# A change to a kernel

A Trainium2 kernel in raw Bass. Each change is traced through the code before it is run; then its result is given, and at the end why.

## The kernel

This version passes the check below. Parts that the changes do not touch are left out, as marked.

~~~python
from contextlib import ExitStack
import concourse.bass as bass
from concourse import mybir
FP32 = mybir.dt.float32
INT32 = mybir.dt.int32
INT16 = mybir.dt.int16
BF16 = mybir.dt.bfloat16
ALU = mybir.AluOpType
ACT = mybir.ActivationFunctionType
AX = mybir.AxisListType
P = 128
TILES = 8
SLOTS = 5
RING = 3
WIN = 72
SLIM = 40
SLIM_ROUNDS = 19
FAR = 2.0 ** 50
NEG = -1e30
SLOPE = 0.2
# ... lines 21 to 26 left out
def gnn(nc, x, src, dst, edge_attr, w0, att_src, att_dst, bias0, w_pre, b_pre, w1, b1, w2, b2, out):
    N, D = x.shape
    E = src.shape[0]
    GE = P * TILES
    GROUPS = -(-E // GE)
    ROUNDS = (GROUPS - 1) // SLOTS
    LAST = GROUPS - 1
    LAST_E = E - LAST * GE
    LAST_T = next(t for t in range(1, TILES + 1) if LAST_E % t == 0 and LAST_E // t <= P)
    assert LAST == ROUNDS * SLOTS and LAST_T == TILES // 2
    D1 = D + 1
# ... lines 38 to 43 left out
    NP = CHUNKS * CN
# ... lines 45 to 50 left out
    MB = 3
# ... lines 52 to 62 left out
    MAXW = -(-(N - 1) // SLIM)
    BITS = N.bit_length()
    ctx = ExitStack()
    with ctx:
        def sb(name, shape, dt=FP32):
            return ctx.enter_context(nc.sbuf_tensor(name, shape, dt))
        def sem(name):
            return ctx.enter_context(nc.semaphore(name))
# ... lines 71 to 74 left out
        iota = sb("iota", [P, NP], mybir.dt.int16)
        node = sb("node", [P, 2 * NP])
        adst, peak = node[:, 0:NP], node[:, NP:2 * NP]
        acc = sb("acc", [D1, NP])
        x1 = sb("x1", [P, NP // P, D2])
        src_i = sb("src_i", [P, SLOTS, TILES], INT32)
        src_last = sb("src_last", [P, LAST_T], INT32)
        src_next = sb("src_next", [P, SLOTS, TILES], INT32)
        dst_i = sb("dst_i", [P, SLOTS, TILES], INT32)
        rows = sb("rows", [P, SLOTS, TILES * D2])
# ... lines 85 to 94 stand in the diff
        fade = sb("fade", [D1, SLOTS, WIN])
        fade_x = sb("fade_x", [D1, WIN])
        onehot_x = sb("onehot_x", [P, TILES * WIN])
        no_node = sb("no_node", [P, TILES], INT32)
        far_dst = sb("far_dst", [P, SLOTS, TILES])
        ident = sb("ident", [P, P])
        ones = sb("ones", [P, P])
        zeros = sb("zeros", [P, P])
# ... lines 103 to 128 left out
        mv = sb("mv", [P, 1, 2 * CB])
        var = sb("var", [P, 2, CB])
        rstd = sb("rstd", [P, 1, CB])
        newton = sb("newton", [P, CB])
# ... lines 133 to 138 stand in the diff
        more = sb("more", [TG, 2, MAXW])
        extra = sb("extra", [TG, 2])
        line = sb("line", [1, 2, GROUPS])
        upto = sb("upto", [1, GROUPS])
        run = sb("run", [1, GROUPS])
        win_tab = sb("win_tab", [1, 3, GROUPS + 1], INT32)
# ... lines 145 to 170 left out
        pair = ctx.enter_context(nc.psum_tensor("pair", [P, 2, 512], FP32))
        bank = [ctx.enter_context(nc.psum_tensor(f"bank{i}", [P, 512], FP32)) if i not in (3, 4) else pair[:, i - 3, :]
# ... lines 173 to 225 left out
        class Edge:
            def __init__(self, n):
                self.src = sems(f"e{n}_src", SLOTS)
                self.dst = sems(f"e{n}_dst", SLOTS)
                self.attr = sems(f"e{n}_attr", SLOTS)
                self.rows = sems(f"e{n}_rows", SLOTS)
                self.free = sem(f"e{n}_free")
                self.pad = sem(f"e{n}_pad")
                self.acc = sem(f"e{n}_acc")
                self.v = sem(f"e{n}_v")
        class Top:
            def __init__(self, n):
                self.top = sem(f"{n}_top")
                self.topt = sem(f"{n}_topt")
                self.away = sem(f"{n}_away")
                self.diag = sem(f"{n}_diag")
                self.topb = sem(f"{n}_topb")
                self.score = sem(f"{n}_score")
                self.slope = sem(f"{n}_slope")
                self.given = sem(f"{n}_given")
                self.shift = sem(f"{n}_shift")
                self.newp = sem(f"{n}_newp")
                self.newpb = sem(f"{n}_newpb")
# ... lines 249 to 261 left out
        e0, e1 = Edge(0), Edge(1)
        t0, tx = Top("t0"), Top("tx")
        x0_acc, x1_acc = sem("x0_acc"), sem("x1_acc")
        x0_v, x1_v = sem("x0_v"), sem("x1_v")
        e0_far = sem("e0_far")
        e0_part = sem("e0_part")
        e0_score = sem("e0_score")
# ... lines 269 to 275 stand in the diff
        p_node, p_node2 = bank[6], bank[7]
        p_half, p_half2, p_half3 = (bank[6], bank[7]), (bank[5], bank[2]), (bank[0], bank[1])
        p_line = bank[7][0:1, 0:2 * GROUPS]
        p_begun = bank[7][0:2 * MCHUNKS, 2 * GROUPS:2 * GROUPS + TG]
        p_since = bank[7][0:1, 0:2 * MCHUNKS]
        p_acc1, px_acc1 = bank[6][0:D, MN:MN + WIN], bank[6][0:D, 0:WIN]
# ... lines 282 to 291 left out
        def tiles_of(g):
            return LAST_T if g is LAST else TILES
        def wide(t, w, n=TILES):
            return t[:, 0:n * w].rearrange("p (j n) -> p j n", j=n)
        def over_tiles(t, w, n=TILES):
            return t[:, None, :].broadcast_to([P, n, w])
        def over_window(t, w, n=TILES):
            return t[:, 0:n, None].broadcast_to([P, n, w])
        def by_half(t, w, n=TILES):
            return t[:, 0:n * w].rearrange("p (h j n) -> p h j n", j=TILES // 2, n=w)
# ... lines 302 to 305 left out
        def first(it):
            return isinstance(it, int) and it == 0
        def second(it):
            return isinstance(it, int) and it == 1
        def x_here(eng, c):
            for i, (a, b) in enumerate(parts):
                if a <= c < b:
                    eng.wait_ge(s_x[i], 16)
            if c == CHUNKS - 1:
                eng.wait_ge(s_x[-1], 16)
        def groups(eng, body, after_round=None, alone=0):
            def one(it, w, then):
                for u in range(SLOTS):
                    body(it * SLOTS + u, it, u, (w,) * (SLOTS - u) + (then,) * (u + 1))
                if after_round:
                    after_round(it)
            for it in range(alone):
                one(it, SLIM, SLIM)
            with eng.Fori(alone, SLIM_ROUNDS - 1) as it:
                one(it, SLIM, SLIM)
            one(SLIM_ROUNDS - 1, SLIM, WIN)
            with eng.Fori(SLIM_ROUNDS, ROUNDS - 1) as it:
# ... lines 328 to 333 stand in the diff
        def due_chunks(eng, k):
            return eng.value_load(due_tab[0:1, bass.ds(k, 1)], min_val=0, max_val=(MCHUNKS + 1) * DUE)
        def due(eng, k, body, packed=None):
            if packed is None:
                packed = due_chunks(eng, k)
            with eng.If((packed & (DUE - 1)) > 0):
                if eng not in due_regs:
                    due_regs[eng] = eng.alloc_register("due"), eng.alloc_register("chunk")
                n_reg, chunk_reg = due_regs[eng]
                eng.reg_alu(n_reg, packed, DUE - 1, ALU.bitwise_and)
                eng.reg_alu(chunk_reg, packed, DUE.bit_length() - 1, ALU.logical_shift_right)
                with eng.Fori(0, eng.snap(n_reg, min_val=0, max_val=MCHUNKS)):
                    body(eng.snap(chunk_reg, min_val=0, max_val=MCHUNKS - 1))
                    eng.reg_add(chunk_reg, chunk_reg, 1)
        def rest(eng, body, last, packed=None):
# ... lines 349 to 380 left out
        class Steps:
            def __init__(self, eng, s, base, most):
                self.eng, self.s, self.base, self.n, self.most = eng, s, base, 0, most
            def step(self, ins):
                self.n += 1
                assert self.n <= self.most
# ... lines 387 to 392 stand in the diff
            def done(self):
                assert self.n == self.most
        block = ctx.enter_context(nc.Block())
        @block.sync
        def _(sp):
            def indices(to, of, u, landed):
                sp.dma_start(to[:, u, :], of[u * GE:(u + 1) * GE].rearrange("(p j) -> p j", j=TILES)).then_inc(landed, 16)
# ... lines 400 to 413 left out
            for u in range(SLOTS):
                sp.wait_ge(e0.src[u], 16)
                sp.dma_start(src_next[:, u, :],
                             src[(SLOTS + u) * GE:(SLOTS + u + 1) * GE].rearrange("(p j) -> p j", j=TILES))\
                    .then_inc(e0.src[u], 16)
            sp.dma_start(w_prex[0:D, :], w_pre).then_inc(s_w, 16)
            sp.dma_start(w_prex[D:D1, :], b_pre.rearrange("(a d) -> a d", a=1)).then_inc(s_w, 16)
# ... lines 421 to 424 left out
            sp.dma_start(w0x[D:D1, 0:D], bias0.rearrange("(a d) -> a d", a=1)).then_inc(s_w, 16)
            sp.wait_ge(s_fill, 2)
            sp.dma_start(acc[D:D1, :].rearrange("o (a b) -> o a b", b=P), ones[0:NP // P, :]).then_inc(s_w, 16)
# ... lines 428 to 434 left out
                sp.wait_ge(a_row, CHUNKS)
                sp.dma_start(table0[(CHUNKS - 1) * CN:N, :], x1[0:LAST_N, (CHUNKS - 1) * CB, :]).then_inc(a_st, 16)
            def load_edges(e, attrs):
# ... lines 438 to 444 stand in the diff
                        sp.dma_start(dst_i[:, u, :], no_node[:, :]).then_inc(e.pad, 16)
                        sp.wait_ge(e.pad, 16)
                    elif attrs or not second(it):
                        sp.dma_start(src_i[0:m, u, 0:t], src[bass.ds(g * GE, n)].rearrange("(p j) -> p j", j=t))\
                            .then_inc(e.src[u], 16)
                    sp.dma_start(dst_i[0:m, u, 0:t], dst[bass.ds(g * GE, n)].rearrange("(p j) -> p j", j=t))\
                        .then_inc(e.dst[u], 16)
                    if attrs:
                        sp.dma_start(attr[0:m, u, 0:t * D],
                                     edge_attr[bass.ds(g * GE, n), :].rearrange("(p j) d -> p (j d)", j=t))\
                            .then_inc(e.attr[u], 16)
                return body
            def load_booked(g, u):
                cut = P * (TILES - 1)
                sp.wait_ge(e1.free, g + 1)
                sp.dma_start(src_i[:, u, 0:TILES - 1], src[bass.ds(g * GE, cut)].rearrange("(p j) -> p j", j=TILES - 1))\
                    .then_inc(e1.src[u], 16)
                sp.dma_start(dst_i[:, u, 0:TILES - 1], dst[bass.ds(g * GE, cut)].rearrange("(p j) -> p j", j=TILES - 1))\
                    .then_inc(e1.dst[u], 16)
                sp.dma_start(dst_i[:, u, TILES - 1:TILES], dst[bass.ds(g * GE + cut, P)].rearrange("(p j) -> p j", j=1))\
                    .then_inc(e1.dst[u], 16)
                sp.dma_start(attr[:, u, 0:(TILES - 1) * D],
                             edge_attr[bass.ds(g * GE, cut), :].rearrange("(p j) d -> p (j d)", j=TILES - 1))\
                    .then_inc(e1.attr[u], 16)
                sp.dma_start(attr[:, u, (TILES - 1) * D:TILES * D], edge_attr[bass.ds(g * GE + cut, P), :])\
                    .then_inc(e1.attr[u], 16)
            def load_booked_src(it):
                sp.wait_ge(g_src16, it + 1)
                for k in range(BOOKED):
                    at = ((it + (it is not ROUNDS - 1)) * SLOTS + k) * GE + P * (TILES - 1)
# ... lines 475 to 513 left out
            sp.wait_ge(e0.free, GROUPS + SLOTS)
# ... lines 515 to 520 left out
        def _(pool):
            pool.memset(ident[:, :], 0.0).then_inc(s_const, 1)
# ... lines 523 to 527 left out
            pool.iota(steps_i[:, 0, :], pattern=[[SLIM, MAXW]], base=SLIM, channel_multiplier=0)
            pool.iota(steps_i[:, 1, :], pattern=[[WIN, MAXW]], base=WIN, channel_multiplier=0).then_inc(s_const, 1)
            pool.iota(key_i[:, :], pattern=[[P, NB]], base=0, channel_multiplier=1)
            pool.iota(iota[:, 0:CN], pattern=[[1, CN]], base=0, channel_multiplier=0).then_inc(s_const, 1)
            pool.wait_ge(s_const, 4)
            def gather(e, table, width):
# ... lines 534 to 540 stand in the diff
                                .then_inc(e.rows[u], 16)
                        return
                    pool.wait_ge(e.src[u], 16 * (it + 1))
                    pool.sem_inc(g_go, 1)
                    if e is e0 and first(it):
# ... lines 546 to 569 left out
        def _(act):
# ... lines 571 to 590 left out
            def turned(c, u, r):
                act.wait_ge(a_t, c + 1)
                act.activation(acc[0:D, columns(c)], bank[6][0:D, :], ACT.Copy).then_inc(a_tc, 1)
            def columns0(c, u, r):
                act.wait_ge(a_col, c + 1)
                act.activation(adst[:, columns(c)], bank[u][:, :], ACT.Copy)
                act.activation(zcol[:, u, :], bank[3 + u][:, :], ACT.Copy, scale=SLOPE).then_inc(a_colc, 1)
            act.sem_inc(a_tc, 1)
            every_chunk((1, turned), (0, columns0))
            act_lo = [act.alloc_register(f"window{u}") for u in range(SLOTS)]
            def away(g, it, u, w):
                first = act.value_load(win_tab[0:1, 0, bass.ds(g, 1)], min_val=0, max_val=(MAXW + 1) << BITS)
                act.reg_alu(act_lo[u], first, (1 << BITS) - 1, ALU.bitwise_and)
                lo = act.snap(act_lo[u], min_val=0, max_val=N - 1)
# ... lines 605 to 612 stand in the diff
                lo = act.snap(act_lo[u], min_val=0, max_val=N - 1)
                act.wait_ge(t0.shift, g + 1)
                act.activation(p_dst[:, 0:w], adst[:, bass.ds(lo, w)], ACT.Copy)
                if first(it):
                    act.wait_ge(e0_score, g + 1)
# ... lines 618 to 648 stand in the diff
                act.activation(unused[:, k:k + 1], zeros[0:1, 0:1], f)
            def middle(c, blocks=MB):
                table_for(ACT.Tanh, 0)
                act.wait_ge(m_rden, c + 1)
                for b in range(blocks):
                    last = act.activation(rowu[:, 0, b * D:(b + 1) * D], p_node[:, b * D1:b * D1 + D], ACT.Tanh,
                                          scale=rden[:, 0, b:b + 1])
# ... lines 656 to 662 left out
                act.activation(colw[0:D, 0, 0:blocks * P], p_node2[0:D, 0:blocks * P], ACT.Copy).then_inc(m_colw, 1)
                act.wait_ge(m_colw, c + 1)
                act.activation(acc[0:D, nodes(c, blocks)], colw[0:D, 0, 0:blocks * P], ACT.Copy).then_inc(m_acc, 1)
# ... lines 666 to 677 left out
            def middle_last(c):
                table_for(ACT.Tanh, 0)
                for k, (a, b) in enumerate(HALVES):
                    act.wait_ge(m_rden, c + 1 + k)
                    for i in range(a, b):
                        last = act.activation(rowu[:, 0, i * D:(i + 1) * D],
                                              p_half[k][:, (i - a) * D1:(i - a) * D1 + D], ACT.Tanh,
                                              scale=rden[:, 0, i:i + 1])
# ... lines 686 to 689 left out
                for k, (a, b) in enumerate(HALVES):
                    act.wait_ge(m_x1t, c + 1 + k)
                    act.activation(colw[0:D, 0, cols((a, b))], p_half[k][0:D, 0:HALF * P], ACT.Copy).then_inc(m_colw, 1)
# ... lines 693 to 701 left out
                act.activation(acc[0:D, nodes(c, REST_B)], colw[0:D, 0, 0:REST_B * P], ACT.Copy).then_inc(m_acc, 1)
                act.activation(x1[:, bass.ds(c * MB, REST_B), 0:D], by_block(xs[:, 0, :]), ACT.Copy)
            act.sem_inc(t0.w, 1)
            act.sem_inc(m_st, 16)
            act.sem_inc(f_st, 16)
# ... lines 707 to 714 stand in the diff
            groups(act, weights, middle_due, alone=2)
            rest(act, middle, middle_last)
            def final(c, blocks=MB):
# ... lines 718 to 746 left out
            def feed(g, it, u):
                act.wait_ge(e1_msg, g + 1)
                act.wait_ge(e1.dst[u], loaded1(it, u))
                act.activation(p_dst1, dst_i[:, u, :], ACT.Copy)
                act.wait_ge(e1.attr[u], loaded1(it, u))
                act.activation(p_attr, attr[:, u, :], ACT.Copy).then_inc(e1_fed, 1)
# ... lines 753 to 758 left out
            def ahead(g, it, u, ws):
                if first(it):
                    if u == 0:
                        shorten_src(it)
                    for c in MARKED[u]:
                        act.wait_ge(h_in[min(c, ERA - 2)], 16 if c < ERA - 2 else 48)
                        act.activation(tab[:, piece(c), 0, :], h32[:, piece(c), :], ACT.Copy).then_inc(h_hi, 1)
                        act.wait_ge(h_rest, c + 1)
                        act.activation(tab[:, piece(c), 1, :], h32[:, piece(c), :], ACT.Copy).then_inc(h_mid, 1)
# ... lines 768 to 773 left out
            act.sem_inc(e1_msg, 1)
            act.sem_inc(g_src16, 1)
# ... lines 776 to 781 left out
        def _(pe):
# ... lines 783 to 785 left out
            pe.transpose(bank[7][0:D, 0:D], w0x[0:D, 0:D], ident[0:D, 0:D]).then_inc(s_prep, 1)
            pe.wait_ge(s_prepc, 1)
            pe.matmul(bank[7][0:D, 128:130], w0t[:, :], att[:, :], start=True, stop=True).then_inc(s_prep, 1)
            pe.wait_ge(s_prepc, 2)
            pe.matmul(bank[7][:, 256:256 + D], att_wide[:, :], w0t[:, :], start=True, stop=True).then_inc(s_prep, 1)
# ... lines 791 to 797 left out
            def by_column(c, u, r):
# ... lines 799 to 802 left out
                pe.matmul(bank[3 + u][:, :], w0both[:, :], xt, start=True, stop=True).then_inc(a_col, 1)
            def lines(c, u, r):
                if c == AT_LINES:
                    pe.wait_ge(s_tab0, 1)
                    for k, n in enumerate(TAB_G):
                        pe.matmul(p_line[:, k * SLIM_G:k * SLIM_G + n], low[:, k:k + 1], ident[0:TG, 0:n],
                                  start=True, stop=True)
                        pe.matmul(p_line[:, GROUPS + k * SLIM_G:GROUPS + k * SLIM_G + n], extra[:, k:k + 1],
                                  ident[0:TG, 0:n], start=True, stop=True)
                    pe.transpose(p_begun, begun[:, :, :].rearrange("p c k -> p (c k)"), ident[0:TG, 0:TG])\
                        .then_inc(s_line, 1)
                if c == AT_WINDOWS + 1:
                    pe.wait_ge(s_begun, 1)
                    pe.matmul(p_since, begun_col[:, :], ident[0:2 * MCHUNKS, 0:2 * MCHUNKS], start=True, stop=True)\
# ... lines 817 to 829 stand in the diff
                                     start=j == 0, stop=j == most - 1)
# ... lines 831 to 854 stand in the diff
                    last = pe.matmul(p_node[:, b * D1:(b + 1) * D1], colv[:, 0, b * P:(b + 1) * P], w0x[:, :],
                                     start=True, stop=True)
                last.then_inc(m_t, 1)
                pe.wait_ge(m_x1, c + 1)
                for b in range(blocks):
                    last = pe.transpose(p_node2[0:D, b * P:(b + 1) * P], xs[:, 0, b * D:(b + 1) * D], ident[:, :])
                last.then_inc(m_x1t, 1)
                pe.wait_ge(m_colw, c + 1)
                for b in range(blocks):
                    last = pe.matmul(p_node2[:, b * D:(b + 1) * D], colw[:, 0, b * P:(b + 1) * P], w_prex[:, :],
# ... lines 865 to 872 stand in the diff
            def middle_last(c):
                for k, (a, b) in enumerate(HALVES):
                    pe.wait_ge(m_col, c + 1 + k)
                    for i in range(a, b):
                        last = pe.matmul(p_half[k][:, (i - a) * D1:(i - a + 1) * D1], colv[:, 0, i * P:(i + 1) * P],
# ... lines 878 to 894 left out
            pe.matmul(p_acc1, zeros[:, 0:D], zeros[:, 0:WIN], start=True, stop=True).then_inc(e1.acc, 1)
# ... lines 896 to 923 left out
            def gather_sum(g, it, u, ws):
# ... lines 925 to 935 left out
                with pe.If(further > 0):
                    before = pe.value_load(win_tab[0:1, 2, bass.ds(g, 1)], min_val=0, max_val=GROUPS * MAXW)
# ... lines 938 to 948 left out
            def final_last(c):
                for k, half in enumerate(HALVES):
                    if k == 0:
                        pe.wait_ge(f_var, c + 1)
                    pe.matmul(p_half[k][0:D, 0:HALF * P], w1s[:, :],
                              acc[0:D, c * MN + half[0] * P:c * MN + half[1] * P], start=True, stop=True).then_inc(f_y1, 1)
# ... lines 955 to 966 left out
        def _(v):
            v.sem_inc(e0.free, SLOTS - 1)
            v.sem_inc(e1.free, SLOTS - 1)
            v.sem_inc(a_peak, RING)
# ... lines 971 to 981 left out
            v.memset(w0x[0:D, D:D1], 0.0).then_inc(s_fill, 1)
# ... lines 983 to 987 left out
            v.tensor_copy(w0t[:, :], bank[7][0:D, 0:D]).then_inc(s_prepc, 1)
            v.wait_ge(s_prep, 2)
            v.tensor_copy(w0att[:, :], bank[7][0:D, 128:130]).then_inc(s_prepc, 1)
# ... lines 991 to 994 left out
            v.tensor_copy(w0src[:, :], bank[7][:, 256:256 + D]).then_inc(s_prepc, 1)
            v.wait_ge(s_prepc, 3)
            def rows_made(c, u, r):
                x_here(v, c)
                chunk = x1[:, bass.ds(c * CB, CB), :]
                v.tensor_tensor(by_block(rowu[:, u, :]), chunk[:, :, 0:D],
# ... lines 1001 to 1007 stand in the diff
                    .then_inc(e0_part, 1)
                v.wait_ge(e0_part, u + 1)
                v.tensor_reduce(rows0(u, 0)[:, :, D1], spare, AX.X, ALU.add).then_inc(e0_score, 1)
            def spans():
# ... lines 1012 to 1014 left out
                v.tensor_reduce(high[:, :], dsts[:, :, :], AX.X, ALU.max).then_inc(s_v, 1)
                v.wait_ge(s_v, 1)
                v.tensor_tensor(high[:, :], high[:, :], low[:, :], ALU.subtract).then_inc(s_v, 1)
# ... lines 1018 to 1025 left out
                v.tensor_reduce(extra[:, :], more[:, :, :], AX.X, ALU.add).then_inc(s_tab0, 1)
            def peaks(c, u, r):
                v.wait_ge(a_colc, c + 1)
                v.tensor_tensor(peak[:, columns(c)], bank[3 + u][:, :], zcol[:, u, :], ALU.max).then_inc(a_peak, 1)
# ... lines 1030 to 1032 left out
            def windows_made():
# ... lines 1034 to 1039 left out
                v.tensor_tensor_scan(upto[:, :], run[:, :], line[:, 1, :], 0.0, ALU.mult, ALU.add).then_inc(s_v, 1)
                v.wait_ge(s_v, 5)
                v.tensor_tensor(win_tab[:, 2, 0:GROUPS], upto[:, :], line[:, 1, :], ALU.subtract).then_inc(s_tab, 1)
            def due_made():
                v.wait_ge(s_since, 1)
                v.wait_ge(s_const, 5)
                v.tensor_reduce(since[:, :], p_since.rearrange("p (c k) -> p c k", k=2), AX.X, ALU.max).then_inc(s_v, 1)
# ... lines 1047 to 1053 left out
                v.tensor_reduce(ready_n[:, 1:ROUNDS + 1], ready[:, :, :], AX.X, ALU.add).then_inc(s_v, 1)
                v.wait_ge(s_v, 8)
                v.scalar_tensor_tensor(due_tab[:, :], ready_n[:, 0:ROUNDS + 1], DUE - 1.0, ready_n[:, 1:ROUNDS + 2],
                                       ALU.mult, ALU.add).then_inc(s_tab, 1)
# ... lines 1058 to 1079 left out
            def window(u, name):
                if u == 0:
                    windows["before"] = v.snap(prev_reg, min_val=0, max_val=N - 1)
                    windows["now"] = v.snap(now_reg, min_val=0, max_val=(MAXW + 1) << BITS)
                now = windows["now"]
                lo_reg, further_reg = v.alloc_register(f"lo_{name}"), v.alloc_register(f"further_{name}")
                v.reg_alu(lo_reg, now, (1 << BITS) - 1, ALU.bitwise_and)
                v.reg_alu(further_reg, now, BITS, ALU.logical_shift_right)
# ... lines 1088 to 1147 stand in the diff
                    with v.Fori(0, further) as k:
                        v.wait_ge(t0.w, g + 2)
                        v.wait_ge(e0.free, g + SLOTS)
                        v.reg_add(at_reg, at_reg, w)
                        at = v.snap(at_reg, min_val=0, max_val=N - 1)
# ... lines 1153 to 1167 stand in the diff
                        v.wait_ge(x0_acc, nx + 1)
# ... lines 1169 to 1174 stand in the diff
            def normed(st, y, blocks, made, rooted, n, to, given):
                for b in range(blocks):
                    last = v.bn_stats(bst[:, b, :], y[:, b, :])
                st.link(last)
                v.sem_inc(s_mark, 1)
# ... lines 1180 to 1182 left out
                here = slice(0, blocks)
                v.tensor_scalar(var[:, 0, here], mv[:, 0, :].rearrange("p (b k) -> p b k", k=2)[:, here, 1], EPS, None,
                                ALU.add).then_inc(made, 1)
# ... lines 1186 to 1195 left out
                last.then_inc(given, 1)
            def middle(c, blocks=MB):
                st = Steps(v, m_v, c * 8, 8)
                v.tensor_copy(colv[:, 0, 0:blocks * P], acc[:, nodes(c, blocks)]).then_inc(m_col, 1)
# ... lines 1200 to 1212 left out
            def normed_last(st, y, made, rooted, n, to, given):
# ... lines 1214 to 1216 left out
                v.tensor_scalar(var[:, 0, :], mv[:, 0, :].rearrange("p (b k) -> p b k", k=2)[:, :, 1], EPS, None,
                                ALU.add).then_inc(made, 1)
# ... lines 1219 to 1223 left out
                for half in HALVES:
# ... lines 1225 to 1227 left out
                    last.then_inc(given, 1)
            def middle_last(c):
# ... lines 1230 to 1239 left out
                for k, (a, b) in enumerate(HALVES):
                    v.wait_ge(m_th, c + 1 + k)
                    st.link(v.tensor_tensor(y[:, a:b, :], y[:, a:b, :], x1[:, c * MB + a:c * MB + b, 0:D], ALU.add))
                    st.link(stats(y, (a, b)))
                normed_last(st, y, m_var, m_dev, c + 1, by_block(xs[:, 0, :]), m_x1)
                st.done()
            def middle_due(it):
# ... lines 1247 to 1259 stand in the diff
            v.memset(src_all[:, BOOKED * P:HC], 0).then_inc(h_zero, 1)
            v.wait_ge(m_acc, MCHUNKS + 1)
            v.sem_inc(g_done, 1)
            v.sem_inc(g_out, 1)
            v.sem_inc(f_var, 1)
# ... lines 1265 to 1274 left out
            def split_and_mark(it, c):
                v.wait_ge(h_hi, c + 1)
                v.tensor_tensor(h32[:, piece(c), :], h32[:, piece(c), :], tab[:, piece(c), 0, :], ALU.subtract).then_inc(h_rest, 1)
                marks(it, c)
                v.wait_ge(h_mid, c + 1)
                v.tensor_tensor(tab[:, piece(c), 2, :], h32[:, piece(c), :], tab[:, piece(c), 1, :], ALU.subtract).then_inc(h_tab, 1)
# ... lines 1281 to 1285 left out
            def marked(g, it, u, lo, w):
                v.wait_ge(e1_fed, g + 1)
                v.tensor_tensor(wide(onehot[:, u, :], w), over_window(p_dst1, w),
                                over_tiles(iota[:, bass.ds(lo, w)], w), ALU.is_equal).then_inc(e1_hot, 1)
            def multiplied(it, u, tiles):
                v.wait_ge(e1.rows[u], gathered1(it, u))
                return v.tensor_tensor(rows[:, u, 0:tiles * D], rows[:, u, 0:tiles * D], p_attr[:, 0:tiles * D], ALU.mult)
            def multiplied_fetched(it, u):
                v.wait_ge(g_out, it * 2 + (u > 0))
                at = slice((TILES - 1) * D, TILES * D)
                return v.tensor_tensor(rows[:, u, at], got[:, u, :], p_attr[:, at], ALU.mult)
            def added(g, prev, w):
                v.wait_ge(e1.acc, g + 1)
                here = bass.ds(prev, w)
                v.tensor_tensor(acc[0:D, here], acc[0:D, here], p_acc1[:, 0:w], ALU.add).then_inc(e1.free, 1)
            def message(g, it, u, ws):
                w = ws[0]
                lo, further, prev = window(u, "1_" + named(it, u, ws))
# ... lines 1304 to 1317 left out
                with v.If(further > 0):
                    before = v.value_load(win_tab[0:1, 2, bass.ds(g, 1)], min_val=0, max_val=GROUPS * MAXW)
                    v.reg_mov(at_reg, lo)
                    with v.Fori(0, further) as k:
                        v.reg_add(at_reg, at_reg, w)
                        at = v.snap(at_reg, min_val=0, max_val=N - 1)
# ... lines 1324 to 1360 left out
            prev = groups(v, message, final_due, alone=1)
# ... lines 1362 to 1401 left out
~~~

## The check

Each version is built for the chip and then run in the instruction-level simulator with its race detector on. The run must end, and the outputs must be finite and agree with the reference within bounds. A version can fail by a data race, a semaphore race, a deadlock, NaN or inf, wrong values, a read of memory that it has not written, or a refusal by the build. The simulator fills memory that was never written with NaN and refuses most reads of bytes that still belong to an earlier tile.

## Change 1, to the kernel above

~~~diff
--- before.py
+++ after.py
@@ -85,10 +85,11 @@
         attr = sb("attr", [P, SLOTS, TILES * D])
         onehot = sb("onehot", [P, SLOTS, TILES * WIN])
         other = sb("other", [P, TILES * WIN])
-        score = sb("score", [P, TILES * WIN])
+        further_score = sb("further_score", [P, TILES * WIN])
         top = sb("top", [P, WIN])
         top_col = sb("top_col", [WIN, 1])
         top_diag = sb("top_diag", [WIN, WIN])
+        further_diag = sb("further_diag", [WIN, WIN])
         cand = sb("cand", [P, WIN])
         newp = sb("newp", [P, WIN])
         drop = sb("drop", [D1, WIN])
@@ -133,6 +134,9 @@
         unused = sb("unused", [1, 4])
         dsts = attr[0:TG, :, :].rearrange("p s n -> p (s n)")[:, 0:2 * GE].bitcast(INT32)\
             .rearrange("p (k e) -> p k e", k=2)
+        score = attr[:, :, :].rearrange("p s n -> p (s n)")[:, 0:SLOTS * TILES * WIN].rearrange("p (u n) -> p u n", u=SLOTS)
+        further_other = attr[:, SLOTS - 1, 0:TILES * WIN]
+        assert SLOTS * TILES * WIN <= (SLOTS - 1) * TILES * D
         low = sb("low", [TG, 2])
         high = sb("high", [TG, 2])
         steps_i = sb("steps_i", [TG, 2, MAXW], INT32)
@@ -269,7 +273,9 @@
         e1_hot, e1_msg, x1_hot = sem("e1_hot"), sem("e1_msg"), sem("x1_hot")
         e1_fed = sem("e1_fed")
         p_top, p_topb, p_newp = bank[0][0:WIN, 0:P], bank[1][:, 0:WIN], bank[1][:, P:P + WIN]
-        p_acc0, px_acc0 = bank[2][0:D1, 0:WIN], bank[2][0:D1, P:P + WIN]
+        px_topb = bank[1][:, 2 * P:2 * P + WIN]
+        p_acc0 = [bank[2][0:D1, u * WIN:(u + 1) * WIN] for u in range(SLOTS)]
+        px_acc0 = bank[2][0:D1, SLOTS * WIN:(SLOTS + 1) * WIN]
         p_src, p_dst = bank[5][:, 0:TILES], bank[5][:, P:P + WIN]
         def p_slope(w, n=TILES):
             return pair[:, 0:n // (TILES // 2), 0:TILES // 2 * w].rearrange("p h (j n) -> p h j n", n=w)
@@ -328,6 +334,10 @@
                 one(it, WIN, WIN)
             one(ROUNDS - 1, WIN, WIN)
             return body(LAST, ROUNDS, 0, (WIN,))
+        def later(g, it, u, k):
+            if it is ROUNDS or (it is ROUNDS - 1 and u + k > SLOTS):
+                return None
+            return g + k, it + (u + k) // SLOTS, (u + k) % SLOTS
         def named(it, u, ws):
             return f"{u}_{ws[0]}_{isinstance(it, int)}_{it is ROUNDS}_{first(it)}_{second(it)}"
         due_regs = {}
@@ -387,6 +397,9 @@
                 ins.then_inc(self.s, 1)
             def wait(self, n=None):
                 self.eng.wait_ge(self.s, self.base + (n or self.n))
+            def skip(self):
+                self.n += 1
+                self.eng.sem_inc(self.s, 1)
             def link(self, ins):
                 self.step(ins)
                 self.wait()
@@ -438,7 +451,7 @@
                 def body(g, it, u, ws):
                     n, t = (LAST_E, LAST_T) if g is LAST else (GE, TILES)
                     m = n // t
-                    sp.wait_ge(e.free, g + 1)
+                    sp.wait_ge(e0.acc if e is e0 else e1.free, g + 1)
                     if first(it) and not attrs:
                         return
                     if g is LAST:
@@ -534,7 +547,7 @@
                 def body(g, it, u, ws):
                     if g is LAST:
                         pool.wait_ge(s_last, 16)
-                        pool.wait_ge(e.free, LAST + 1)
+                        pool.wait_ge(e0.acc if e is e0 else e1.free, LAST + 1)
                         for j in range(LAST_T):
                             pool.indirect_dma_start(rows[:, u, j * width:(j + 1) * width], None, table,
                                                     bass.IndirectOffsetOnAxis(ap=src_last[:, j:j + 1], axis=0))\
@@ -605,8 +618,9 @@
                 act.wait_ge(e0.dst[u], 16 * (it + 1))
                 act.activation(far_dst[:, u, :], dst_i[:, u, :], ACT.Copy, scale=-FAR).then_inc(e0_far, 1)
                 act.wait_ge(e0_far, g + 1)
+                act.wait_ge(t0.shift, g + 1)
                 for j in range(tiles_of(g)):
-                    last = act.activation(wide(onehot[:, u, :], w)[:, j, :], iota[:, bass.ds(lo, w)], ACT.Square,
+                    last = act.activation(wide(other, w)[:, j, :], iota[:, bass.ds(lo, w)], ACT.Square,
                                           scale=FAR, bias=far_dst[:, u, j:j + 1])
                 last.then_inc(t0.away, 1)
             def given(g, it, u, w):
@@ -618,31 +632,29 @@
                 else:
                     act.wait_ge(e0.rows[u], gathered(g, it))
                 act.activation(p_src, rows0(u, it)[:, :, D1], ACT.Copy).then_inc(t0.given, 1)
+            def sloped(g, it, u, w):
+                act.wait_ge(t0.shift, g + 2)
+                act.activation(p_slope(w, tiles_of(g)), by_half(score[:, u, :], w, tiles_of(g)), ACT.Copy, scale=SLOPE)\
+                    .then_inc(t0.slope, 1)
             def weights(g, it, u, ws):
                 w = ws[0]
-                if g is not LAST and u > 0:
-                    away(g + 1, it + (u + 1) // SLOTS, (u + 1) % SLOTS, ws[1])
-                act.wait_ge(t0.shift, g + 2)
-                act.activation(p_slope(w, tiles_of(g)), by_half(score[:, :], w, tiles_of(g)), ACT.Copy, scale=SLOPE).then_inc(t0.slope, 1)
                 act.wait_ge(t0.newp, g + 1)
                 act.activation(p_newp[:, 0:w], newp[:, 0:w], ACT.Copy).then_inc(t0.newpb, 1)
-                if g is not LAST:
-                    if u < SLOTS - 1:
-                        given(g + 1, it, u + 1, ws[1])
-                    else:
-                        given(g + 1, it + 1, 0, ws[1])
                 act.wait_ge(t0.score, g + 1)
                 act.activation(fade[:, u, 0:w], drop[:, 0:w], ACT.Exp)
-                act.activation(onehot[:, u, 0:tiles_of(g) * w], score[:, 0:tiles_of(g) * w], ACT.Exp).then_inc(t0.w, 1)
+                act.activation(onehot[:, u, 0:tiles_of(g) * w], score[:, u, 0:tiles_of(g) * w], ACT.Exp).then_inc(t0.w, 1)
                 further = act.value_load(win_tab[0:1, 1, bass.ds(g, 1)], min_val=0, max_val=MAXW)
                 with act.If(further > 0):
                     before = act.value_load(win_tab[0:1, 2, bass.ds(g, 1)], min_val=0, max_val=GROUPS * MAXW)
                     with act.Fori(0, further) as k:
                         act.wait_ge(tx.score, before + k + 1)
                         act.activation(fade_x[:, 0:w], drop[:, 0:w], ACT.Exp)
-                        act.activation(onehot_x[:, 0:TILES * w], score[:, 0:TILES * w], ACT.Exp).then_inc(tx.w, 1)
-                if u == SLOTS - 1 and it is not ROUNDS - 1:
-                    away(g + 2, it + 1, 1, ws[2])
+                        act.activation(onehot_x[:, 0:TILES * w], further_score[:, 0:TILES * w], ACT.Exp).then_inc(tx.w, 1)
+                if later(g, it, u, 2):
+                    given(*later(g, it, u, 2), ws[2])
+                    sloped(*later(g, it, u, 2), ws[2])
+                if later(g, it, u, 3):
+                    away(*later(g, it, u, 3), ws[3])
             act.wait_ge(s_const, 5)
             act.wait_ge(s_tab, 2)
             def table_for(f, k):
@@ -707,8 +719,10 @@
             act.sem_inc(t0.shift, 1)
             away(0, 0, 0, SLIM)
             act.wait_ge(a_peak, CHUNKS + RING)
-            given(0, 0, 0, SLIM)
-            away(1, 0, 1, SLIM)
+            for u in range(2):
+                given(u, 0, u, SLIM)
+                sloped(u, 0, u, SLIM)
+                away(u + 1, 0, u + 1, SLIM)
             def middle_due(it):
                 due(act, it, middle)
                 table_for(ACT.Exp, 3)
@@ -817,13 +831,15 @@
                         .then_inc(s_since, 1)
             every_chunk((1, turn), (0, by_column), (0, lines))
             pe.wait_ge(a_peak, CHUNKS + RING)
-            pe.matmul(p_acc0, zeros[:, 0:D1], zeros[:, 0:WIN], start=True, stop=True).then_inc(e0.acc, 1)
+            pe.sem_inc(e0.acc, SLOTS - 1)
+            pe.matmul(p_acc0[SLOTS - 1], zeros[:, 0:D1], zeros[:, 0:WIN], start=True, stop=True).then_inc(e0.acc, 1)
             pe.wait_ge(s_tab, 2)
-            def spread_top(t, n, w):
+            def turn_top(t, n):
                 pe.wait_ge(t.top, n)
                 pe.transpose(p_top, top[:, :], ident[:, :]).then_inc(t.topt, 1)
+            def spread_top(t, n, w, diag, to):
                 pe.wait_ge(t.diag, n)
-                pe.matmul(p_topb[:, 0:w], ones[0:w, :], top_diag[0:w, 0:w], start=True, stop=True).then_inc(t.topb, 1)
+                pe.matmul(to[:, 0:w], ones[0:w, :], diag[0:w, 0:w], start=True, stop=True).then_inc(t.topb, 1)
             def window_sum(total, weights, it, u, tiles, w, most=TILES):
                 for j in tiles:
                     last = pe.matmul(total[:, 0:w], rows0(u, it)[:, j, 0:D1], wide(weights, w)[:, j, :],
@@ -831,24 +847,24 @@
                 return last
             def attend(g, it, u, ws):
                 w = ws[0]
+                if later(g, it, u, 1):
+                    spread_top(t0, g + 2, ws[1], top_diag, p_topb)
                 further = pe.value_load(win_tab[0:1, 1, bass.ds(g, 1)], min_val=0, max_val=MAXW)
                 with pe.If(further > 0):
                     before = pe.value_load(win_tab[0:1, 2, bass.ds(g, 1)], min_val=0, max_val=GROUPS * MAXW)
                     with pe.Fori(0, further) as k:
-                        spread_top(tx, before + k + 1, w)
+                        turn_top(tx, before + k + 1)
+                        spread_top(tx, before + k + 1, w, further_diag, px_topb)
                         pe.wait_ge(tx.w, before + k + 1)
                         window_sum(px_acc0, onehot_x[:, :], it, u, range(TILES), w).then_inc(x0_acc, 1)
                         pe.wait_ge(x0_v, (before + k + 1) * 11)
                 pe.wait_ge(t0.w, g + 2)
-                pe.wait_ge(e0.free, g + SLOTS)
-                if g is LAST:
-                    window_sum(p_acc0, onehot[:, u, :], it, u, range(LAST_T), w, LAST_T).then_inc(e0.acc, 1)
-                    return
-                window_sum(p_acc0, onehot[:, u, :], it, u, range(TILES // 2), w)
-                if u == SLOTS - 1:
-                    due(pe, it, middle)
-                spread_top(t0, g + 2, ws[1])
-                window_sum(p_acc0, onehot[:, u, :], it, u, range(TILES // 2, TILES), w).then_inc(e0.acc, 1)
+                pe.wait_ge(e0.free, g + 1)
+                window_sum(p_acc0[u], onehot[:, u, :], it, u, range(tiles_of(g)), w, tiles_of(g)).then_inc(e0.acc, 1)
+                if later(g, it, u, 2):
+                    turn_top(t0, g + 3)
+            def middle_due(it):
+                due(pe, it, middle)
             def middle(c, blocks=MB):
                 pe.wait_ge(m_col, c + 1)
                 for b in range(blocks):
@@ -865,8 +881,10 @@
                                      start=True, stop=True)
                 last.then_inc(m_h, 1)
             pe.wait_ge(s_w, 16 * 8)
-            spread_top(t0, 1, SLIM)
-            groups(pe, attend, alone=2)
+            turn_top(t0, 1)
+            spread_top(t0, 1, SLIM, top_diag, p_topb)
+            turn_top(t0, 2)
+            groups(pe, attend, middle_due, alone=2)
             def unread(n):
                 for _ in range(n):
                     pe.matmul(bank[0][:, 0:P], ident[:, :], ones[:, 0:P], start=True, stop=True)
@@ -1001,7 +1019,7 @@
                                 w0src[:, None, :].broadcast_to([P, CB, D]), ALU.mult).then_inc(a_v, 1)
                 v.wait_ge(a_v, c + 1)
                 v.tensor_reduce(chunk[:, :, D1], by_block(rowu[:, u, :]), AX.X, ALU.add).then_inc(a_row, 1)
-            spare = attr[:, 3, :].rearrange("p (j d) -> p j d", j=TILES)
+            spare = attr[:, SLOTS - 1, :].rearrange("p (j d) -> p j d", j=TILES)
             def score_column(u):
                 v.wait_ge(e0.rows[u], 16 * TILES)
                 v.tensor_tensor(spare, rows0(u, 0)[:, :, 0:D], w0src[:, None, :].broadcast_to([P, TILES, D]), ALU.mult)\
@@ -1088,60 +1106,73 @@
                 lo = v.snap(lo_reg, True, min_val=0, max_val=N - 1)
                 further = v.snap(further_reg, True, min_val=0, max_val=MAXW)
                 return lo, further, windows["before"]
-            def scores(st, lo, it, u, w):
-                st.link(v.tensor_tensor(wide(other, w), over_window(dst_i[:, u, :], w),
+            def further_scores(st, lo, it, u, w):
+                st.link(v.tensor_tensor(wide(further_other, w), over_window(dst_i[:, u, :], w),
                                         over_tiles(iota[:, bass.ds(lo, w)], w), ALU.not_equal))
-                st.link(v.scalar_tensor_tensor(wide(other, w), wide(other, w), NEG,
+                st.link(v.scalar_tensor_tensor(wide(further_other, w), wide(further_other, w), NEG,
                                                over_window(rows0(u, it)[:, :, D1], w), ALU.mult, ALU.add))
-            def largest(t, w, n=TILES):
-                v.tensor_reduce(top[:, 0:w], other[:, 0:n * w].rearrange("p (j n) -> p n j", j=n), AX.X, ALU.max)\
+            def largest(t, of, w, n=TILES):
+                v.tensor_reduce(top[:, 0:w], of[:, 0:n * w].rearrange("p (j n) -> p n j", j=n), AX.X, ALU.max)\
                     .then_inc(t.top, 1)
-            def shift(st, lo, w):
-                st.step(v.tensor_tensor(wide(score, w), wide(other, w), over_tiles(adst[:, bass.ds(lo, w)], w), ALU.add))
-            def top_node(st, t, n, w):
+            def further_shift(st, lo, w):
+                st.step(v.tensor_tensor(wide(further_score, w), wide(further_other, w), over_tiles(adst[:, bass.ds(lo, w)], w),
+                                        ALU.add))
+            def top_node(st, t, n, w, diag):
                 v.wait_ge(t.topt, n)
                 st.link(v.tensor_reduce(top_col[0:w, :], p_top[0:w, :], AX.X, ALU.max))
-                v.tensor_scalar(top_diag[0:w, 0:w], ident[0:w, 0:w], top_col[0:w, 0:1], None, ALU.mult)\
+                v.tensor_scalar(diag[0:w, 0:w], ident[0:w, 0:w], top_col[0:w, 0:1], None, ALU.mult)\
                     .then_inc(t.diag, 1)
-            def candidate(st, t, n, here, w):
+            def candidate(st, t, n, here, w, spread):
                 v.wait_ge(t.topb, n)
-                st.link(v.tensor_tensor(cand[:, 0:w], p_topb[:, 0:w], adst[:, here], ALU.add))
+                st.link(v.tensor_tensor(cand[:, 0:w], spread[:, 0:w], adst[:, here], ALU.add))
                 st.link(v.scalar_tensor_tensor(cand[:, 0:w], cand[:, 0:w], SLOPE, cand[:, 0:w], ALU.mult, ALU.max))
+            def started(st, g, it, u, w):
+                v.wait_ge(t0.away, g + 1)
+                v.wait_ge(t0.given, g + 1)
+                n = tiles_of(g)
+                st.link(v.scalar_tensor_tensor(wide(other, w, n), wide(other, w, n), -1.0,
+                                               over_window(p_src, w, n), ALU.mult, ALU.add))
+                largest(t0, other, w, n)
+                v.tensor_tensor(wide(score[:, u, :], w, n), wide(other, w, n), over_tiles(p_dst[:, 0:w], w, n), ALU.add)\
+                    .then_inc(t0.shift, 1)
+            def bent(st, g, it, u, w):
+                n = tiles_of(g)
+                v.wait_ge(t0.slope, g + 1)
+                st.step(v.tensor_tensor(by_half(score[:, u, :], w, n), by_half(score[:, u, :], w, n), p_slope(w, n), ALU.max))
             STEPS0 = 8
+            AHEAD0 = 4
             STEPSX = 11
             def attend(g, it, u, ws):
                 w = ws[0]
                 lo, further, prev = window(u, "0_" + named(it, u, ws))
-                st = Steps(v, e0.v, g * STEPS0, STEPS0)
-                v.wait_ge(t0.away, g + 1)
-                v.wait_ge(t0.given, g + 1)
+                st = Steps(v, e0.v, AHEAD0 + g * STEPS0, STEPS0)
                 here = bass.ds(lo, w)
                 n = tiles_of(g)
-                st.link(v.scalar_tensor_tensor(wide(other, w, n), wide(onehot[:, u, :], w, n), -1.0,
-                                               over_window(p_src, w, n), ALU.mult, ALU.add))
-                largest(t0, w, n)
+                candidate(st, t0, g + 1, here, w, p_topb)
+                v.tensor_tensor(newp[:, 0:w], cand[:, 0:w], peak[:, here], ALU.max).then_inc(t0.newp, 1)
                 after = None if g is LAST else load_window(g + 1)
+                v.wait_ge(t0.newp, g + 1)
                 v.wait_ge(t0.w, g + 1)
-                v.tensor_tensor(wide(score, w, n), wide(other, w, n), over_tiles(p_dst[:, 0:w], w, n), ALU.add)\
-                    .then_inc(t0.shift, 1)
-                if first(it) and u < SLOTS - 1:
-                    score_column(u + 1)
-                top_node(st, t0, g + 1, w)
-                v.wait_ge(t0.slope, g + 1)
-                st.step(v.tensor_tensor(by_half(score, w, n), by_half(score, w, n), p_slope(w, n), ALU.max))
-                candidate(st, t0, g + 1, here, w)
-                v.tensor_tensor(newp[:, 0:w], cand[:, 0:w], peak[:, here], ALU.max).then_inc(t0.newp, 1)
-                v.wait_ge(t0.newp, g + 1)
                 st.step(v.tensor_tensor(drop[:, 0:w], peak[0:D1, here], newp[0:D1, 0:w], ALU.subtract))
+                if later(g, it, u, 1):
+                    bent(st, *later(g, it, u, 1), ws[1])
+                else:
+                    st.skip()
+                v.wait_ge(t0.newpb, g + 1)
+                v.tensor_tensor(wide(score[:, u, :], w, n), wide(score[:, u, :], w, n), over_tiles(p_newp[:, 0:w], w, n),
+                                ALU.subtract).then_inc(t0.score, 1)
+                st.wait()
+                st.step(v.tensor_tensor(peak[:, here], cand[:, 0:w], peak[:, here], ALU.max))
                 before_here = bass.ds(prev, w)
+                v.wait_ge(e0.free, g + SLOTS - 1)
                 st.link(v.tensor_tensor(acc[:, before_here], acc[:, before_here], fade[:, (u - 1) % SLOTS, 0:w], ALU.mult))
-                v.wait_ge(e0.acc, g + 1)
-                v.tensor_tensor(acc[:, before_here], acc[:, before_here], p_acc0[:, 0:w], ALU.add).then_inc(e0.free, 1)
-                v.wait_ge(t0.newpb, g + 1)
-                v.tensor_tensor(wide(score, w, n), wide(score, w, n), over_tiles(p_newp[:, 0:w], w, n), ALU.subtract)\
-                    .then_inc(t0.score, 1)
-                st.step(v.tensor_tensor(peak[:, here], cand[:, 0:w], peak[:, here], ALU.max))
-                st.done()
+                v.wait_ge(e0.acc, g + SLOTS)
+                v.tensor_tensor(acc[:, before_here], acc[:, before_here], p_acc0[(u - 1) % SLOTS][:, 0:w], ALU.add)\
+                    .then_inc(e0.free, 1)
+                if later(g, it, u, 1):
+                    top_node(st, t0, g + 2, ws[1], top_diag)
+                else:
+                    st.skip()
                 with v.If(further > 0):
                     before = v.value_load(win_tab[0:1, 2, bass.ds(g, 1)], min_val=0, max_val=GROUPS * MAXW)
                     v.reg_mov(at_reg, lo)
@@ -1153,15 +1184,16 @@
                         nx = v.snap(before + k, min_val=0, max_val=GROUPS * MAXW)
                         there = bass.ds(at, w)
                         sx = Steps(v, x0_v, nx * STEPSX, STEPSX)
-                        scores(sx, at, it, u, w)
-                        largest(tx, w)
-                        shift(sx, at, w)
-                        top_node(sx, tx, nx + 1, w)
-                        v.scalar_tensor_tensor(wide(score, w), wide(score, w), SLOPE, wide(score, w), ALU.mult, ALU.max)
-                        candidate(sx, tx, nx + 1, there, w)
+                        further_scores(sx, at, it, u, w)
+                        largest(tx, further_other, w)
+                        further_shift(sx, at, w)
+                        top_node(sx, tx, nx + 1, w, further_diag)
+                        v.scalar_tensor_tensor(wide(further_score, w), wide(further_score, w), SLOPE, wide(further_score, w),
+                                               ALU.mult, ALU.max)
+                        candidate(sx, tx, nx + 1, there, w, px_topb)
                         sx.link(v.tensor_tensor(newp[:, 0:w], cand[:, 0:w], peak[:, there], ALU.max))
                         sx.step(v.tensor_tensor(drop[:, 0:w], peak[0:D1, there], newp[0:D1, 0:w], ALU.subtract))
-                        v.tensor_tensor(wide(score, w), wide(score, w), over_tiles(newp[:, 0:w], w),
+                        v.tensor_tensor(wide(further_score, w), wide(further_score, w), over_tiles(newp[:, 0:w], w),
                                         ALU.subtract).then_inc(tx.score, 1)
                         sx.wait()
                         sx.step(v.tensor_tensor(peak[:, there], cand[:, 0:w], peak[:, there], ALU.max))
@@ -1169,6 +1201,13 @@
                         sx.link(v.tensor_tensor(acc[:, there], acc[:, there], fade_x[:, 0:w], ALU.mult))
                         sx.link(v.tensor_tensor(acc[:, there], acc[:, there], px_acc0[:, 0:w], ALU.add))
                         sx.done()
+                if later(g, it, u, 2):
+                    if first(it) and u + 2 < SLOTS:
+                        score_column(u + 2)
+                    started(st, *later(g, it, u, 2), ws[2])
+                else:
+                    st.skip()
+                st.done()
                 if g is not LAST:
                     set_window(lo, after, (u + 1) % SLOTS)
                 return lo
@@ -1247,13 +1286,21 @@
                 v.wait_ge(e0.free, it * SLOTS + 2 * SLOTS - 1)
                 due(v, it, middle)
             v.wait_ge(s_w, 16 * 8)
+            ahead = Steps(v, e0.v, 0, AHEAD0)
+            started(ahead, 0, 0, 0, SLIM)
+            score_column(1)
+            bent(ahead, 0, 0, 0, SLIM)
+            top_node(ahead, t0, 1, SLIM, top_diag)
+            started(ahead, 1, 0, 1, SLIM)
+            ahead.done()
             set_window(0, load_window(0), 0)
             prev = groups(v, attend, middle_due, alone=2)
             left = due_chunks(v, ROUNDS)
-            v.wait_ge(e0.acc, GROUPS + 1)
+            v.wait_ge(e0.acc, GROUPS + SLOTS)
+            v.wait_ge(e0.free, GROUPS + SLOTS - 1)
             v.tensor_tensor(acc[:, bass.ds(prev, WIN)], acc[:, bass.ds(prev, WIN)], fade[:, 0, :], ALU.mult).then_inc(s_v, 1)
             v.wait_ge(s_v, 9)
-            v.tensor_tensor(acc[:, bass.ds(prev, WIN)], acc[:, bass.ds(prev, WIN)], p_acc0, ALU.add).then_inc(e0.free, 1)
+            v.tensor_tensor(acc[:, bass.ds(prev, WIN)], acc[:, bass.ds(prev, WIN)], p_acc0[0], ALU.add).then_inc(e0.free, 1)
             v.wait_ge(e0.free, GROUPS + SLOTS)
             rest(v, middle, middle_last, left)
             v.memset(h32[:, FULL, :], 0.0)
~~~

### Trace

1. The hunks, in order.
- SBUF: `score` becomes `further_score`; `further_diag` is added.
- `score` is now five slots of 576 elements laid over `attr`; `further_other` lies in `attr` slot 4; an assert.
- PSUM: `px_topb` at column 256 of bank 1; `p_acc0[u]` at column 72u and `px_acc0` at column 360 of bank 2.
- `later` gives the group k ahead; `Steps.skip` is a `sem_inc`.
- SP and Pool wait on `e0.acc` instead of `e0.free`.
- ACT: `away` writes `other` and waits on `t0.shift`; `sloped` is split off; `given` and `sloped` run two groups ahead, `away` three; new prologue.
- PE: `e0.acc` preset by 4; `turn_top` split from `spread_top`; `window_sum` in one piece, with `e0.free` waited at `g + 1`; `middle` after the round.
- DVE: `spare` moves to slot 4; `started` and `bent` run ahead; the further loop gets its own buffers; new prologue and tail.

2. Space and shapes. Bank 2 ends at 6 × 72 = 432 of 512 columns, bank 1 at 328. SBUF grows by 288 bytes a partition. The assert needs 2880 ≤ 32·D, so D ≥ 90. D is not printed, so the assert stays untested. Inside the rounds `ws` has six entries, and `ws[3]` is taken only when `later` returns a group.

3. Step counts. `attend`: `candidate` 2, `drop` 1, `bent` or skip 1, `peak` 1, `acc` multiply 1, `top_node` or skip 1, `started` or skip 1, which is 8. The prologue counts 1+1+1+1 = `AHEAD0`. In `LAST` the skip may raise `e0.v` before `drop` ends, but `st.wait()` asks for base + 4, which needs both.

4. Semaphore values. `t0.shift` starts at 1, and `started(g)` makes it g+2. `e0.acc` is 5 after the zero matmul, and the sum of group g makes it g+6. `e0.free` starts at 4, and the add in group g makes it g+5. `t0.w` is g+2 after the Exp of g.

5. Can the lookahead hang? DVE group g waits `topb` g+1 (PE group g−1), `slope` g+2 (ACT group g−1), `e0.acc` g+5 (sum g−1), `topt` g+2 (end of PE group g−1), then `away` and `given` at g+3. `away(g+2)` is issued in ACT group g−1. `given(g+2)` follows the Exp of g and wants `shift` g+3, from DVE group g−1. `away(g+3)` needs `dst_i`, loaded once `e0.acc` reaches g+4, the sum of g−2. In the prologue: `away(0)`, `given(0)`, `started(0)` (shift 2), `sloped(0)`, `away(1)`, `given(1)` with `score_column(1)`, `started(1)` (shift 3). The first `score_column(0)` is not among the printed lines. All three engines run `middle` after slot 4. No cycle appears.

6. Slot reuse by DMA. SP reloads slot u at `e0.acc` ≥ g+1, the sum of g−5, the last reader of `rows`. DVE's `further_scores` reads `dst_i` before `pe.wait_ge(x0_v, (before + k + 1) * 11)`, which precedes that sum. Closed.

7. `other`, `score`, banks 3 to 5. `away(g)` waits `shift` g+1, raised by the last instruction of `started(g−1)`, after `largest`. `sloped(g+2)` writes banks 3 and 4 after `shift` g+4; `bent(g+1)` read them earlier in the same DVE group. `given(g)` writes bank 5 after `shift` g+1. `started(g+2)` rewrites a `score` slot last read by the Exp of g−3, and `v.wait_ge(t0.w, g + 1)` covers it. The subtract on `score[:, u, :]` follows `bent(g)`, waited by `st.wait()` one group before, or by the link in `top_node` for g = 0. The second pass loads `attr` over `score`; the calls of those loads are left out.

8. `spare` and `further_other` share slot 4. Is the reduce of `spare` finished before the next write? `started` waits `given`, which in round 0 waits `e0_score`. The chain holds.

9. Banks 0 and 1. `turn_top(t0, g + 3)` follows `top` g+3, raised after the `top_node` read of group g. `spread_top` writes `p_topb` after `diag` g+2, later than the `p_newp` read of group g. ACT writes `p_newp` after `newp` g+2, later than `candidate`. `px_topb` is written after `tx.diag` and read after `tx.topb`. One engine at a time uses each bank.

10. The width change. At g = 95, DVE adds `p_acc0[4][:, 0:72]` for a 40-wide group. Columns 40 to 71 hold the zeros of `pe.matmul(p_acc0[SLOTS - 1], zeros...)`. The Trainium skill, "PSUM — Partial Sum Buffer", states that a starting matmul clears the bits and leaves the data, so the zeros remain. The tail reads `p_acc0[0]`, written 72 wide by `LAST`.

11. Bank 2 in an ordinary group. DVE group g reads `p_acc0[(u - 1) % SLOTS]`; PE group g writes `p_acc0[u]`. The old wait `pe.wait_ge(e0.free, g + SLOTS)` held the write behind that read. The new `g + 1` is met by the add of group g−4. Does another line order them? `spread_top(t0, g + 2, ...)` waits `diag` g+2, raised in `top_node`, which DVE runs after the add and behind a link. For g = 0, a middle g, and g = LAST−1 (u + 1 = 5 is not above `SLOTS`), that wait exists. The next read waits `e0.acc` g+6. Closed for these groups.

12. Bank 2 in `LAST`. Here `it is ROUNDS`, so `later` returns None and PE skips `spread_top`. With `further` zero, its waits are `t0.w` ≥ LAST+2 and `e0.free` ≥ LAST+1. The first traces to the Exp of `LAST`, which waits `t0.score` LAST+1. DVE raises that with the subtract, which stands before the `peak` step, the multiply and the add that reads `p_acc0[4]`. The second is met four groups early. The add waits only `e0.acc` ≥ LAST+5, the sum of LAST−1. So PE writes columns 0 to 71 of bank 2 and DVE reads columns 288 to 359, both on partitions 0 to D, and neither waits for the other. The same page of the Trainium skill states that two engines on one bank and quadrant collide even on disjoint columns. Only a nonzero `further` in `LAST` would order them, through `x0_v`; that group has half the tiles and a 72-wide window, so zero is likely.

13. Weighing. No hang, miscount or unwritten read was found in the printed lines. The assert of step 2 depends on the unprinted D, and an author's own assert probably holds. The one fault traced is the unordered pair of step 12, the PE write and the DVE read in bank 2 at the last group. The bytes differ and the overlap in time is possible rather than certain, so a pass remains conceivable. The forecast is a PSUM bank conflict at `LAST`.

Verdict before the run: it fails with a data race (chance of passing: 36 in 100).

### Result

The version failed with a data race.

~~~text
PsumBankConflict: PSUM bank conflict (core 0): DVE READ(bank2) and the earlier PE WRITE(bank2) both use PSUM bank 4, partitions 0-31, and nothing orders them: the earlier instruction is PE instruction #2179 and engine DVE is only synchronized with PE instructions through #2175.
Prior Instruction I-8726 :  PE Matmult out=[dt.float32@bank2_set:[[512, 97], [1, 72]]] in=[dt.float32@onehot_set+216:[[2880, 128], [1, 72]], dt.float32@rows_set+294:[[3920, 128], [1, 97]]] start_tensor_calc=False stop_tensor_calc=True tile_size=(128, 128) tile_position=(0, 0)  update:S[e0_acc]++1
Current Instruction I-17251 : DVE TensorTensor wait:S[e0_acc]>=200 out=[dt.float32@acc_set:R[DVE_tmp_17247][[6656, 97], [1, 72]]] in=[dt.float32@acc_set:R[DVE_tmp_17247][[6656, 97], [1, 72]], dt.float32@bank2_set+288:[[512, 97], [1, 72]]] op=AluOpType.add  update:S[e0_free]++1
~~~

## Trying a fix

Step 12 found this fault. `e0_acc>=200` makes g = LAST = 195. `bank2_set+288` is `p_acc0[4]`; the PE matmul writes `p_acc0[0]` with tile 3 (`onehot_set+216`) of `LAST_T`. PE needs `e0.free` at g + `SLOTS` before `window_sum`, with no reliance on `spread_top`.

~~~diff
--- before.py
+++ after.py
@@ -860,5 +860,5 @@
                         pe.wait_ge(x0_v, (before + k + 1) * 11)
                 pe.wait_ge(t0.w, g + 2)
-                pe.wait_ge(e0.free, g + 1)
+                pe.wait_ge(e0.free, g + SLOTS)
                 window_sum(p_acc0[u], onehot[:, u, :], it, u, range(tiles_of(g)), w, tiles_of(g)).then_inc(e0.acc, 1)
                 if later(g, it, u, 2):
~~~

The add of `LAST` raises `e0.free` to 200 and waits only for the sum of LAST−1, so the new wait is reachable and puts the PE write behind the read. In other groups `diag` already implied this order, so no cycle is added. Counts and space are unchanged. The remaining risk is a fault after the first pass, such as an `attr` load over `score`; a pass is likely. Chance of passing: 88 in 100.

The patched version passed the check.

The run confirms that the new wait is reachable and that no later fault hid behind the first, the `attr` loads guessed at included; the patched version was not run on a chip. It cures the fault. Given up is the slack of `g + 1` in `LAST`; elsewhere `diag` already ordered the pair. "Waits only for the sum of LAST−1" holds among PE's sums alone: `v.wait_ge(t0.newpb, g + 1)` and `v.wait_ge(e0.free, g + SLOTS - 1)` also precede that add.

## Why change 1 failed

The deciding rule is in the Trainium skill, "PSUM — Partial Sum Buffer": two engines that use one bank and quadrant at the same time collide even on disjoint columns. Separate column ranges therefore do not replace a wait.

Before the change, `pe.wait_ge(e0.free, g + SLOTS)` held each PE write behind the DVE read of the same group. On a chip, an overlap in time would raise the collision error and could corrupt the read (not run).

The trace in hindsight. Step 12 decided it, and it holds. The result settles three doubts. The 97 partitions give D = 96, so the assert of step 2 holds, 2880 ≤ 3072. Step 12 guessed `further` zero in `LAST`; the missing order bears that out. Step 13 left room for a pass because overlap in time was uncertain, but the detector reports a missing order, whatever the timing. Steps 5 and 7 met left-out lines: `score_column(0)` and the calls of the second-pass loads of `attr`. The patched version passed, so no second fault lay there under this check.

To carry over. When a PE wait is loosened because accumulators were split into column ranges of one PSUM bank, check that some wait still orders each PE write against each DVE read of that bank in the same quadrant. Check it separately in the last group, where lookahead steps and their waits are skipped.
